# A change to a kernel

A Trainium2 kernel in raw Bass. Each change is traced through the code before it is run; then its result is given, and at the end why.

## The inputs

From the reference program:

~~~python
kernel_name = 'mk_decoder_postln_d4_seqx_r8_9a095b'
~~~

The reference program's inputs, by name, type and shape:

~~~text
x: float32 [16, 128, 128]
ctx_1024: float32 [16, 128, 128]
mask_BxSxS2_ik1: int32 [16, 128, 128]
mask_BxS2_if1: int32 [16, 128]
L0_attn_W_ih: float32 [80, 128]
L0_attn_W_hh: float32 [80, 20]
L0_attn_b_ih: float32 [80]
L0_attn_b_hh: float32 [80]
L0_attn_W_mu: float32 [3, 20]
L0_attn_b_mu: float32 [3]
L0_attn_W_sig: float32 [1, 20]
L0_attn_b_sig: float32 [1]
L0_xattn_Wq: float32 [128, 128]
L0_xattn_bq: float32 [128]
L0_xattn_Wk: float32 [128, 128]
L0_xattn_bk: float32 [128]
L0_xattn_Wv: float32 [128, 128]
L0_xattn_bv: float32 [128]
L0_xattn_Wo: float32 [128, 128]
L0_xattn_bo: float32 [128]
L0_ffn_g_info: float32 [12, 2, 128]
L0_ffn_W_qkv: float32 [128, 384]
L0_ffn_W_proj: float32 [128, 128]
L0_ffn_b_proj: float32 [128]
L1_attn_Wqkv: float32 [384, 128]
L1_attn_bqkv: float32 [384]
L1_attn_Wout: float32 [128, 128]
L1_attn_bout: float32 [128]
L1_attn_gamma: float32 [128]
L1_attn_beta: float32 [128]
L1_xattn_Wq: float32 [128, 128]
L1_xattn_bq: float32 [128]
L1_xattn_Wk: float32 [128, 128]
L1_xattn_bk: float32 [128]
L1_xattn_Wv: float32 [128, 128]
L1_xattn_bv: float32 [128]
L1_ffn_ln1_g: float32 [128]
L1_ffn_ln1_b: float32 [128]
L1_ffn_w1: float32 [512, 128]
L1_ffn_b1: float32 [512]
L1_ffn_ln2_g: float32 [512]
L1_ffn_ln2_b: float32 [512]
L1_ffn_w2: float32 [128, 512]
L1_ffn_b2: float32 [128]
L2_attn_q_w1: float32 [128, 512]
L2_attn_q_b1: float32 [512]
L2_attn_q_w2: float32 [512, 128]
L2_attn_q_b2: float32 [128]
L2_attn_k_w1: float32 [128, 512]
L2_attn_k_b1: float32 [512]
L2_attn_k_w2: float32 [512, 128]
L2_attn_k_b2: float32 [128]
L2_attn_v_w1: float32 [128, 512]
L2_attn_v_b1: float32 [512]
L2_attn_v_w2: float32 [512, 128]
L2_attn_v_b2: float32 [128]
L2_attn_proj_w: float32 [128, 128]
L2_attn_proj_b: float32 [128]
L2_xattn_Wq: float32 [128, 128]
L2_xattn_bq: float32 [128]
L2_xattn_Wk: float32 [128, 128]
L2_xattn_bk: float32 [128]
L2_xattn_Wv: float32 [128, 128]
L2_xattn_bv: float32 [128]
L2_xattn_Wo: float32 [128, 128]
L2_xattn_bo: float32 [128]
L2_ffn_ln1_g: float32 [128]
L2_ffn_ln1_b: float32 [128]
L2_ffn_w1: float32 [512, 128]
L2_ffn_b1: float32 [512]
L2_ffn_ln2_g: float32 [512]
L2_ffn_ln2_b: float32 [512]
L2_ffn_w2: float32 [128, 512]
L2_ffn_b2: float32 [128]
L3_attn_Wq: float32 [128, 128]
L3_attn_bq: float32 [128]
L3_attn_Wk: float32 [128, 8]
L3_attn_bk: float32 [8]
L3_attn_Wv: float32 [128, 8]
L3_attn_bv: float32 [8]
L3_attn_Wo: float32 [128, 128]
L3_attn_bo: float32 [128]
L3_xattn_ln_m_g: float32 [128]
L3_xattn_ln_m_b: float32 [128]
L3_xattn_ln_l_g: float32 [128]
L3_xattn_ln_l_b: float32 [128]
L3_xattn_Wq: float32 [128, 1024]
L3_xattn_Wkv: float32 [128, 2048]
L3_xattn_Wout: float32 [1024, 128]
L3_ffn_Wg: float32 [8, 128]
L3_ffn_W1: float32 [8, 512, 128]
L3_ffn_b1: float32 [8, 512]
L3_ffn_Wo: float32 [128, 256]
L3_ffn_bo: float32 [128]
~~~

## The kernel

This version passes the check below. Parts that the changes do not touch are left out, as marked.

~~~python
import math
from contextlib import ExitStack
import numpy as np
import concourse.bass as bass
from concourse import mybir
F32 = mybir.dt.float32
BF16 = mybir.dt.bfloat16
I32 = mybir.dt.int32
ACT = mybir.ActivationFunctionType
ALU = mybir.AluOpType
AXX = mybir.AxisListType.X
BATCH, TOK, DIM, HEADS = 16, 128, 128, 16
HD = DIM // HEADS
# ... lines 14 to 16 left out
LSTM_H, REG = 20, 5
FF = 512
EXPERTS, XH, XD = 8, 16, 64
# ... lines 20 to 22 left out
REG_ROWS = HEADS * REG
# ... lines 24 to 28 left out
class Columns:
    def __init__(self, *sizes):
        self.at, end = {}, 0
# ... lines 32 to 35 left out
    def __call__(self, name, of=0, width=None):
        a, n = self.at[name]
        return slice(a + of, a + (n if width is None else of + width))
# ... lines 39 to 54 left out
CONST = Columns(("ident", 128), ("rel", 128), ("tri", 128), ("triT", 128), ("causal", 128),
                ("cos", 128), ("sin", 128), ("headmask", HEADS), ("tilemask", 4), ("foldmask", 4), ("blockmask", 128),
                ("regsel", 128), ("notreg", 1), ("regscale", 1), ("minushalf", 16),
                ("step", 128), ("earlier", 64), ("seqmask", BATCH), ("second", 1))
VAUG = slice(0, 512)
ARENA = 11200
ATT = Columns(("kept", 512), ("x", 128), ("c", 128), ("xcT", 128), ("qT", 128), ("kT", 128),
              ("wide", 512), ("P", 2048), ("PT", 2048), ("O", 128), ("OnT", 128), ("r", 128),
              ("m", 16), ("rec", 16), ("stats", 8), ("mv", 4), ("rstd", 1), ("m2", 4),
              ("regq", REG_ROWS))
# ... lines 65 to 69 left out
MLP_TOK = MLP_SEQS * TOK
MLP = Columns(("kept", 512), ("xT", 2 * MLP_TOK), ("G", 6 * FF))
assert MLP.size <= QKV_KEPT
LAT = Columns(("n", 256), ("nT", 256), ("qT", 1024), ("kT", 2048),
              ("V", 2 * XH * XD), ("P", 2048), ("PT", 2048), ("O", 1024), ("r", 128),
              ("m", 16), ("rec", 16), ("stats", 16), ("mv", 4), ("rstd", 4))
MOE = Columns(("sig", 768), ("t", 1024), ("acc", 512), ("accT", 512), ("base", 256), ("r", 256), ("stats", 12), ("mv", 4),
              ("rstd", 2))
MOE_AT = LAT.at["kT"][0]
assert MOE_AT + MOE.size <= LAT.at["PT"][0]
FF1 = Columns(("xn", 128), ("xnT", 128), ("u", FF), ("uT", FF), ("xb", 128), ("r", 128), ("stats", 18), ("mv", 6),
              ("rstd", 3))
assert QKV_KEPT + FF1.size <= ARENA
FF2 = Columns(("h", 128), ("hbT", 64), ("u", FF), ("n", FF), ("nbT", FF // 2), ("xb", 128), ("r", 128), ("stats", 18),
              ("mv", 6), ("rstd", 3), ("peak", 2), ("unit", 2), ("scale", 2), ("back", 2))
assert QKV_KEPT + FF2.size <= ARENA
LIN = Columns(("xT", 128), ("e", 256), ("f", 256), ("wide", 512), ("PT", 1024), ("OT", 512), ("O", 128), ("OnT", 128),
              ("rec", 16), ("xb", 128), ("yg", 128), ("r", 128), ("stats", 12), ("mv", 4), ("rstd", 2))
LIN_AT = QKV_KEPT + 1344
assert LIN_AT + LIN.size <= ARENA
for c in (ATT, MLP, LAT):
    assert c.size <= ARENA
def decoder(nc, x_tok, x_T, ctx_tok, ctx_T, mask, mask_row, w_early, w_late, w_last, w_rest, bias, cols, rows,
            const, out, last=S_MOE):
    ctx = ExitStack()
    with ctx:
        def sb(name, shape, dt=F32):
            return ctx.enter_context(nc.sbuf_tensor(name, shape, dt))
        def sem(name):
            return ctx.enter_context(nc.semaphore(name))
        x_all = sb("x_all", [128, BATCH, DIM])
        xT_all = sb("xT_all", [128, BATCH, TOK])
        ctx_all = xT_all
        ctxT_all = sb("ctxT_all", [128, BATCH, TOK])
        maskadd = sb("maskadd", [128, BATCH, TOK], BF16)
        WA = sb("WA", [128, max(W_EARLY.size, W_LATE.size)])
        WB = sb("WB", [128, W_REST.size])
        bias3 = sb("bias3", [128, 128 * BIAS_COLS], BF16)
        minus_round = sb("minus_round", [128, 1])
        plus_round = sb("plus_round", [128, 1])
        half_b = sb("half_b", [128, 128], BF16)
        R = sb("R", [128, ROWS.size])
        C = sb("C", [128, CONST.size])
        arena = [sb(f"arena{s}", [128, ARENA]) for s in range(2)]
        ident_b = sb("ident_b", [128, 128], BF16)
# ... lines 115 to 120 stand in the diff
        bcols = sb("bcols", [128, COLS.size])
        gates = sb("gates", [LSTM_H, 5, BATCH])
        prod = sb("prod", [LSTM_H, 2, BATCH])
        hid = [sb(f"hid{k}", [128, BATCH]) for k in range(2)]
        mu_cols = sb("mu_cols", [128, 4, BATCH])
        m_cols = [sb(f"m_cols{s}", [128, 128], BF16) for s in range(2)]
        m_rows = [sb(f"m_rows{s}", [128, 128], BF16) for s in range(2)]
        pick_b = sb("pick_b", [128, 4, 128], BF16)
        comb = sb("comb", [128, BATCH, EXPERTS])
        comb_sum = sb("comb_sum", [128, BATCH])
        mrow = sb("mrow", [128, BATCH, TOK], BF16)
        ps = [[ctx.enter_context(nc.psum_tensor(f"ps{s}_{k}", [128, 512], F32)) for k in range(4)]
              for s in range(2)]
        ident = C[:, CONST("ident")]
        def cst(name):
            return C[:, CONST(name)]
        def heads(ap, h=4):
            return ap.rearrange("p (h k) -> p h k", h=h)
        first_in = sem("first_in")
        bias_rows = sem("bias_rows")
        loaded = sem("loaded")
        bias_in = sem("bias_in")
        mask_in = sem("mask_in")
        late_in = sem("late_in")
        rest_in = sem("rest_in")
# ... lines 146 to 151 stand in the diff
        w_mean = sem("w_mean")
        w_tern = sem("w_tern")
        gates_sum = sem("gates_sum")
        gates_tanh = sem("gates_tanh")
        cell_new = sem("cell_new")
        cell_tanh = sem("cell_tanh")
        hid_new = sem("hid_new")
        musig_sum = sem("musig_sum")
        scan_exp = sem("scan_exp")
        scan_out = sem("scan_out")
        scan_ps = sem("scan_ps")
        scan_cols = sem("scan_cols")
        pos_sq = sem("pos_sq")
        pos_w = sem("pos_w")
        pos_masked = sem("pos_masked")
        pos_T = sem("pos_T")
        pos_T_sb = sem("pos_T_sb")
        staged = sem("staged")
        xT_ps = sem("xT_ps")
        xT_sb = sem("xT_sb")
        y_ps = sem("y_ps")
        var_ok = sem("var_ok")
        rstd_ok = sem("rstd_ok")
        qkv_ps = sem("qkv_ps")
        qk_sb = sem("qk_sb")
        v_sb = sem("v_sb")
        s_ps = sem("s_ps")
        pT_sb = sem("pT_sb")
        oT_ps = sem("oT_ps")
        oT_sb = sem("oT_sb")
        o_ps = sem("o_ps")
        o_sb = sem("o_sb")
        on_ps = sem("on_ps")
        on_sb = sem("on_sb")
        q_wide = sem("q_wide")
        m_cut = sem("m_cut")
        mT_ps = sem("mT_ps")
        mT_sb = sem("mT_sb")
        sT_ps = sem("sT_ps")
        y_read = sem("y_read")
        sim_q = sem("sim_q")
        sim_mid = sem("sim_mid")
        sim_rows = sem("sim_rows")
        reg_ps = sem("reg_ps")
        reg_m = sem("reg_m")
        reg_e = sem("reg_e")
# ... lines 198 to 291 left out
        def v_(s, cols, name, of=0, width=None):
            return arena[s][:, cols(name, of, width)]
        def add_bias(out_ap, name, of=0, width=None, stop=True):
            return nc.tensor.matmul(out_ap, ones_b[:, :], bias3[:, BIAS(name, of, width)],
# ... lines 296 to 305 left out
        def rstd(pool, wait_sem, done_sem, run, i, s, cols, n=1, d=0):
            pool.wait_ge(wait_sem, nth(run, i, s + d))
            nc.gpsimd.tensor_tensor(v_(s, cols, "rstd", 0, n), v_(s, cols, "mv", 1, 2 * n - 1)[:, ::2] if n > 1
                                    else v_(s, cols, "mv", 1, 1),
                                    cst("minushalf")[:, 0:n], ALU.pow).then_inc(done_sem, 1)
# ... lines 311 to 317 left out
        def norm(dve, s, cols, dst, src, at=0):
            return nc.vector.tensor_scalar(dst, src, v_(s, cols, "mv", 2 * at, 1),
                                           v_(s, cols, "rstd", at, 1), ALU.subtract, ALU.mult)
        def norm_affine(dve, s, cols, dst, src, gamma, beta, at=0):
# ... lines 322 to 352 left out
        ORDER = (1, 2, 3, 0)
        BIASED = (1, 3)
        WIDE_Q, OT, TURN = 0, 512, 1280
        T_ORDER = (2, 0, 3, 1)
# ... lines 357 to 403 left out
        def satt_pool(pool, sub, kind):
            st = st_run[sub]
            def wides(n):
# ... lines 407 to 416 left out
                nc.gpsimd.tensor_tensor(heads(v_(n % 2, ATT, "P", WIDE_Q, 512)),
                                        src.unsqueeze(1).broadcast_to([128, 4, 128]),
                                        cst("tilemask").unsqueeze(2).broadcast_to([128, 4, 128]),
                                        ALU.mult).then_inc(q_wide, 1)
            def finish(n):
                pool.wait_ge(var_ok, of_run(tail_run[sub], n))
                nc.gpsimd.tensor_tensor(v_(n % 2, ATT, "rstd"), v_(n % 2, ATT, "mv", 1, 1), cst("minushalf")[:, 0:1],
                                        ALU.pow).then_inc(rstd_ok, 1)
            def side(n):
                nc.gpsimd.tensor_scalar(side_of(n), side_T[:, 1, :], cst("seqmask")[:, n:n + 1], None,
# ... lines 427 to 444 left out
        def satt_pe(pe, sub, kind, W, name, bias_name, mask_kind, out_w=384, out_name=None):
            out_name = out_name or name
            a, st = att_run[sub], st_run[sub]
            def rows(t):
                return slice(32 * t, 32 * t + 32)
            def keys_of(n):
                return kept_of(sub, n, 1) if kind == "kept" else v_(n % 2, ATT, "kT")
            def entered(n):
                if sub == S_X0:
                    pe.wait_ge(var_ok, of_run(tail_run[S_LSTM], BATCH - 2 + n))
                elif sub == S_X2 and n == 1:
                    pe.wait_ge(y_read, of_run(st_run[S_SELF2], BATCH - 2))
                elif sub == S_MQA and n == 0:
# ... lines 458 to 465 left out
            def front_qk(n):
# ... lines 467 to 473 left out
                for m, (w, of, src) in enumerate(parts):
                    o = ps[n % 2][1][:, 128 * m:128 * m + 128]
                    nc.tensor.matmul(o, W[:, name_cols(w, of, 128)], src, start=True, stop=False,
                                     skip_group_check=True)
                    mm = nc.tensor.matmul(o, bias3[:, BIAS(w, of, 128)], ones_b[:, :], start=False, stop=True,
                                          skip_group_check=True)
                mm.then_inc(qkv_ps, 1)
            def front_v(n):
                if kind == "kept":
                    return
                o = v_part(sub, n)
                nc.tensor.matmul(o, ctxT_all[:, n, :] if kind == "cross" else v_(n % 2, ATT, "xcT"),
                                 W[:, name_cols(name, 256, 128)], start=True, stop=False, skip_group_check=True)
                add_bias(o, bias_name, 256, 128).then_inc(qkv_ps, 1)
            def scores(n):
                z = n % 2
                pe.wait_ge(q_wide, of_run(st, n))
                if kind == "kept":
                    pe.wait_ge(kept_sb, kept_count(sub, n, 1))
                    if n == 1:
                        pe.wait_ge(kept_sb, kept_count(sub, BATCH - 1, 2))
                else:
                    pe.wait_ge(v_sb, of_run(a, n))
                if sub == S_REG:
                    pe.wait_ge(reg_Tsb, n + 1)
                if n == 0:
                    if sub == S_REG:
                        pe.wait_ge(kept_sb, kept_count(S_REG, 4, 2))
                        pe.wait_ge(y_read, of_run(st_run[S_X0], BATCH - 1))
                    if sub == S_X2:
                        pe.wait_ge(y_read, of_run(st_run[S_SELF2], BATCH - 1))
                elif n == 1:
                    if sub == S_MQA:
                        pe.wait_ge(f_var, LIN_STEPS + F1_STEPS + f2_count(BATCH + F2_R - 1))
                if n > 1:
                    pe.wait_ge(o_sb, of_run(a, n - 2))
                if n > 2:
                    pe.wait_ge(y_read, of_run(st, n - 3))
                for j in range(4):
                    for t in ORDER:
                        mm = nc.tensor.matmul(ps[z][t][:, 128 * j:128 * j + 128],
                                              v_(z, ATT, "P", WIDE_Q + 128 * j, 128)[rows(t), :],
                                              keys_of(n)[rows(t), :], start=j == 0,
                                              stop=mask_kind is None, skip_group_check=True)
                        if mask_kind is None and j == 3:
                            mm.then_inc(s_ps, 1)
                if mask_kind == "sides":
                    pe.wait_ge(side_ok, n + 1)
                    for t in ORDER:
# ... lines 523 to 533 stand in the diff
                if sub == S_REG and n == 0:
                    pe.wait_ge(kept_sb, kept_count(S_REG, BATCH - 1, 2))
                nc.tensor.matmul(ps[(n + 1) % 2][2][:, 0:128], m_cols[n % 2][:, :], ident_b[:, :], start=True,
                                 stop=True, skip_group_check=True).then_inc(mT_ps, 1)
            def scores_T(n):
                s = n % 2
                for t in T_ORDER:
                    nc.tensor.matmul(ps[s][t][:, :], keys_of(n)[rows(t), :], v_(s, ATT, "P", WIDE_Q, 512)[rows(t), :],
                                     start=True, stop=False, skip_group_check=True)
                if mask_kind == "sides":
                    for t in T_ORDER:
# ... lines 545 to 554 stand in the diff
                s = n % 2
                pe.wait_ge(mT_sb, of_run(st, n))
                for j in range(4):
                    for t in banks:
                        mm = nc.tensor.matmul(ps[s][t][:, 128 * j:128 * j + 128], pick_b[rows(t), j, :],
                                              m_rows[s][rows(t), :], start=False, stop=True, skip_group_check=True)
                        if j == 3:
                            mm.then_inc(sT_ps, 1)
            def values(n, banks):
                s = n % 2
                va = own_heads(s)
                for t in banks:
                    if t == T_ORDER[0]:
                        pe.wait_ge(v_sb, of_run(a, n))
                    pe.wait_ge(pT_sb, of_run(a, n, GROUPS, T_ORDER.index(t) + 1))
                    for j in range(4):
                        mm = nc.tensor.matmul(ps[s][2][PAD * j:PAD * (j + 1), t * 128:(t + 1) * 128],
                                              va[:, 4 * t + j, :], v_(s, ATT, "PT", 128 * (4 * t + j), 128),
                                              start=True, stop=True, skip_group_check=True)
                if banks == T_ORDER[2:]:
                    mm.then_inc(oT_ps, 1)
            def heads_T(n):
                s = n % 2
                pe.wait_ge(oT_sb, of_run(a, n))
                for t in range(GROUPS):
                    mm = nc.tensor.transpose(ps[s][3][:, t * 128:(t + 1) * 128],
                                             v_(s, ATT, "P", OT + 128 * t, 128), ident)
                mm.then_inc(o_ps, 1)
            def turned(n):
                pe.wait_ge(o_sb, of_run(a, n))
                to = ps[(n + 1) % 2][0][:, 256:384]
                if sub != S_REG:
                    nc.tensor.transpose(to, v_(n % 2, ATT, "O"), ident).then_inc(on_ps, 1)
                    return
                pe.wait_ge(reg_om, n + 1)
                nc.tensor.matmul(to, v_(n % 2, ATT, "O"), ident, start=True, stop=False, skip_group_check=True)
                nc.tensor.matmul(to, reg_(n, "wide")[0:REG_ROWS, :], cst("regsel")[0:REG_ROWS, :], start=False, stop=True,
                                 skip_group_check=True).then_inc(on_ps, 1)
            def output(n):
                pe.wait_ge(on_sb, of_run(a, n))
                y = ps[(n + 1) % 2][0][:, 384:512]
                nc.tensor.matmul(y, v_(n % 2, ATT, "OnT"), W[:, name_cols(out_name, out_w, 128)], start=True, stop=False,
                                 skip_group_check=True)
                mm = add_bias(y, bias_name, 384, 128) if bias_name else add_bias(y, "reg_out" if sub == S_REG else "self2_out")
                mm.then_inc(y_ps, 1)
            def reg_scores(n):
                pe.wait_ge(side_ok, n + 1)
                pe.wait_ge(reg_q, n // 4 + 1)
                bank = ps[n % 2][1][0:REG_ROWS, 0:128]
                nc.tensor.matmul(bank, reg_rows[:, REG_ROWS * n:REG_ROWS * n + REG_ROWS], keys_of(n), start=True, stop=False,
                                 skip_group_check=True)
                return nc.tensor.matmul(bank, negrow_b[0:32, :], side_of(n)[0:32, :], start=False, stop=True,
                                        skip_group_check=True)
            def reg_keep(k):
# ... lines 609 to 611 left out
                elif k == -1:
# ... lines 613 to 615 left out
            def reg_turn(n):
                pe.wait_ge(reg_e, n + 1)
                nc.tensor.transpose(ps[n % 2][1][:, 128:128 + REG_ROWS], reg_(n, "x")[0:REG_ROWS, :],
                                    ident[0:REG_ROWS, 0:REG_ROWS]).then_inc(reg_T, 1)
            def reg_values(n):
                pe.wait_ge(v_sb, of_run(a, n))
                return nc.tensor.matmul(ps[(n - 1) % 2][1][0:REG_ROWS, 256:384], reg_(n, "c", REG_ROWS),
                                        own_heads(n % 2)[:, :, 0:HD], start=True, stop=True, skip_group_check=True)
            early = T_ORDER if sub == S_MQA else T_ORDER[:2]
            for k in att_steps():
# ... lines 626 to 638 left out
                if has(k):
                    if len(early) < GROUPS:
                        fold_T(k, T_ORDER[2:])
                    values(k, T_ORDER[:2])
# ... lines 643 to 648 left out
                if has(k):
                    values(k, T_ORDER[2:])
# ... lines 651 to 671 left out
        def satt_act(act, sub, kind):
            a, st = att_run[sub], st_run[sub]
            for k in att_steps():
# ... lines 675 to 678 left out
                if sub == S_REG and has(k + 1):
                    act.wait_ge(reg_T, k + 2)
                    nc.scalar.copy(reg_(k + 1, "c", REG_ROWS), ps[(k + 1) % 2][1][:, 128:128 + REG_ROWS]).then_inc(reg_Tsb, 1)
                if has(k):
                    for m, t in enumerate(T_ORDER):
# ... lines 684 to 715 left out
                if sub == S_REG and has(n):
                    act.wait_ge(reg_m, n + 1)
                    nc.scalar.activation(reg_(n, "x")[0:REG_ROWS, :], ps[n % 2][1][0:REG_ROWS, 0:128], ACT.Exp,
                                         bias=reg_(n, "m2", 1)[0:REG_ROWS, :], scale=SCALE,
                                         accum_out=v_(s, ATT, "m2", 1, 1)[0:REG_ROWS, :]).then_inc(reg_e, 1)
# ... lines 721 to 727 left out
        def satt_dve(dve, sub, kind):
            a, st = att_run[sub], st_run[sub]
            def rope(n):
# ... lines 731 to 733 left out
                for dst, at, table in ((qk, 0, "cos"), (turn, 256, "sin")):
                    nc.vector.tensor_tensor(heads(dst, 2), heads(ps[z][1][:, at:at + 256], 2),
                                            cst(table).unsqueeze(1).broadcast_to([128, 2, 128]), ALU.mult)
                dve.drain()
                nc.vector.tensor_tensor(qk, qk, turn, ALU.add).then_inc(qk_sb, 1)
            def maxima(n, of, to):
                z = n % 2
                for m in range(of, to):
                    t = ORDER[m]
                    dve.wait_ge(s_ps, of_run(a, n, GROUPS, m + 1))
                    nc.vector.tensor_reduce(v_(z, ATT, "m", 4 * t, 4), heads(ps[z][t][:, :]), AXX, ALU.max)
            def cut_up(n):
                m = heads(v_(n % 2, ATT, "m"))
# ... lines 747 to 751 left out
            def divided(n):
# ... lines 753 to 758 left out
                to, each = v_(z, ATT, "O").rearrange("p (h d) -> p h d", d=HD), rec.unsqueeze(2).broadcast_to([128, HEADS, HD])
                if sub == S_REG:
                    nc.vector.scalar_tensor_tensor(to, o[:, :, 0:HD], cst("regscale"), each, ALU.mult,
                                                   ALU.mult).then_inc(o_sb, 1)
                    return
                nc.vector.tensor_tensor(to, o[:, :, 0:HD], each, ALU.mult).then_inc(o_sb, 1)
# ... lines 765 to 775 left out
            def reg_masked(n):
                m2 = v_(n % 2, ATT, "m2")
                nc.vector.reciprocal(m2[0:REG_ROWS, 3:4], m2[0:REG_ROWS, 1:2])
                dve.drain()
                nc.vector.scalar_tensor_tensor(reg_(n, "wide")[0:REG_ROWS, :], ps[(n - 1) % 2][1][0:REG_ROWS, 256:384],
                                               m2[0:REG_ROWS, 3:4], cst("blockmask")[0:REG_ROWS, :], ALU.mult,
                                               ALU.mult).then_inc(reg_om, 1)
            def reg_max(n):
                m2 = v_(n % 2, ATT, "m2")
                nc.vector.tensor_reduce(m2[0:REG_ROWS, 2:3], ps[n % 2][1][0:REG_ROWS, 0:128], AXX, ALU.max)
                dve.drain()
                nc.vector.tensor_scalar(m2[0:REG_ROWS, 0:1], m2[0:REG_ROWS, 2:3], -SCALE, None, ALU.mult).then_inc(reg_m, 1)
# ... lines 788 to 800 left out
                if has(k - 2):
                    normed(k - 2)
                if has(k + 1):
                    maxima(k + 1, 2, 4)
                    cut_up(k + 1)
                if sub == S_REG and k + 1 < BATCH:
                    dve.wait_ge(reg_ps, k + 3)
                    if has(k + 1):
                        reg_masked(k + 1)
                    if has(k + 2):
                        reg_max(k + 2)
        xt_run = {S_X0: 0, S_X1: 1, S_X2: 2, S_MQA: 3, S_LAT: 4}
        staged_run = {S_LSTM: 0, S_X1: 1}
        att_run = {S_X0: 0, S_REG: 1, S_SELF2: 2, S_X2: 3, S_MQA: 4}
        qkv_run = {S_X0: 0, S_X2: 1, S_MQA: 2}
        qk_run = {S_X0: 0, S_X2: 1, S_MQA: 2}
        st_run = {S_X0: 0, S_REG: 1, S_SELF2: 2, S_X2: 3, S_MQA: 4}
        kept_run = {S_REG: 0, S_SELF2: 1}
        mid_run = {S_LSTM: 0, S_LAT: 1}
        tail_run = {S_LSTM: 0, S_X0: 1, S_REG: 2, S_X1: 3, S_SELF2: 4, S_X2: 5,
                    S_MQA: 6, S_LAT: 7, S_MOE: 8}
        def name_cols(name, of=0, width=None):
            c = W_EARLY if name in W_EARLY.at else W_REST if name in W_REST.at else W_LATE
            return c(name, of, width)
        def loads(sp):
            sp.dma_start(bias_cols[:, :], bias).then_inc(bias_in, 16)
            sp.dma_start(WA[:, 0:164], w_early[:, 0:164]).then_inc(first_in, 16)
            sp.dma_start(C[:, :], const).then_inc(first_in, 16)
            sp.dma_start(xT_all[:, :, :], x_T).then_inc(first_in, 16)
            sp.wait_ge(bias_cut, 1)
            sp.wait_ge(rows_zero, 1)
            for k in range(3):
                sp.dma_start(bias3[k:k + 1, 0:LSTM_BIAS], bias_parts[0:LSTM_ROWS, k, :]).then_inc(bias_rows, 16)
            sp.dma_start(R[:, :], rows).then_inc(loaded, 16)
            sp.dma_start(WA[:, W_EARLY("ff1_up", 0, 2 * FF)], w_early[:, W_EARLY("ff1_up", 0, 2 * FF)]).then_inc(loaded, 16)
            sp.dma_start(WB[:, :], w_rest).then_inc(loaded, 16)
            sp.dma_start(x_all[:, :, :], x_tok).then_inc(loaded, 16)
            sp.dma_start(bcols[:, :], cols).then_inc(rest_in, 16)
            sp.dma_start(arena[1][:, 0:2048].bitcast(I32), mask).then_inc(mask_in, 16)
            sp.dma_start(arena[1][0:1, 2048:4096].bitcast(I32), mask_row).then_inc(mask_in, 16)
            sp.wait_ge(rows_zero, 2)
            for k in range(3):
                sp.dma_start(bias3[k:k + 1, LSTM_BIAS:], bias_parts[LSTM_ROWS:128, k, :]).then_inc(rest_in, 16)
            sp.dma_start(ctxT_all[:, :, :], ctx_T).then_inc(rest_in, 16)
            a, b = 164, W_EARLY.at["ff1_up"][0]
# ... lines 846 to 851 stand in the diff
        TERN = (("ff1_up", 0), ("ff1_down", 1), ("ff2_up", 2), ("ff2_down", 3))
        def W_of(name, of=0, width=None):
            return (WA if name in W_EARLY.at or name in W_LATE.at else WB)[:, name_cols(name, of, width)]
        SUMS = (0, 96)
        def abs_act(act, n):
            if n == 0:
                act.wait_ge(loaded, 16 * loads_early)
            (name, k), half = TERN[n // 2], n % 2
            nc.scalar.activation(abs_out[:, 256 * half:256 * half + 256], W_of(name, 256 * half, 256), ACT.Abs,
                                 accum_out=small[:, SUMS[half] + k:SUMS[half] + k + 1])
            act.drain()
            act.sem_inc(w_sum, 1)
        def mean_pe(pe):
            pe.wait_ge(w_sum, 2 * len(TERN))
            for half, at in enumerate(SUMS):
                mm = nc.tensor.matmul(ps[1][1][:, 0:4], ones_f[:, :], small[:, at:at + 4], start=half == 0, stop=half == 1)
            mm.then_inc(w_mean, 1)
        def start_dve(dve):
            nc.vector.memset(ones_f[:, :], 1.0)
            nc.vector.memset(ones_b[:, :], 1.0)
            for k in range(2):
                nc.vector.memset(hid[k][:, :], 0.0)
            nc.vector.memset(gates[:, :, :], 0.0)
            nc.vector.memset(half_b[:, :], 0.5)
            nc.vector.memset(minus_round[:, :], -ROUND)
            nc.vector.memset(plus_round[:, :], ROUND)
            for s in range(2):
                nc.vector.memset(m_cols[s][:, :], 0.0)
            dve.wait_ge(bias_in, 16)
            hi, mid, lo = (bias_parts[:, k, :] for k in range(3))
            b = bias_cols[:, :]
            nc.vector.tensor_copy(hi, b)
            dve.drain()
            nc.vector.tensor_tensor(b, b, hi, ALU.subtract)
            dve.drain()
            nc.vector.tensor_copy(mid, b)
            dve.drain()
            nc.vector.tensor_tensor(lo, b, mid, ALU.subtract).then_inc(bias_cut, 1)
            dve.wait_ge(first_in, 16 * loads_first)
# ... lines 891 to 897 stand in the diff
            nc.vector.tensor_scalar(hh[:, 60:80], hh[:, 60:80], 0.5, None, ALU.mult)
            nc.vector.tensor_scalar(ms, ms, 0.5, None, ALU.mult)
            dve.drain()
            dve.sem_inc(const_b, 1)
        def mean_dve(dve, n):
            mean, inv, back = small[:, 4:8], small[:, 8:12], small[:, 12:16]
            if n == 0:
                g = R[:, ROWS("g_query")]
                nc.vector.tensor_tensor(gsq[:, :], g, g, ALU.mult)
                return
            dve.drain()
            if n == 1:
                nc.vector.tensor_reduce(small[:, 16:32], gsq[:, :].rearrange("p (h d) -> p h d", d=HD), AXX, ALU.add)
            elif n == 2:
                dve.wait_ge(w_mean, 1)
                nc.vector.tensor_scalar(mean, ps[1][1][:, 0:4], 1.0 / (DIM * FF), 1e-5, ALU.mult, ALU.max)
            elif n == 3:
                nc.vector.reciprocal(inv, mean)
            else:
                nc.vector.reciprocal(back, inv).then_inc(w_mean, 1)
        ones_f = arena[0][:, KEPT_END:KEPT_END + 128]
        bias_cols = arena[1][:, 4096:4096 + BIAS_COLS]
        bias_parts = arena[1][:, 4352:4352 + (3 * BIAS_COLS + 1) // 2].bitcast(BF16)[:, 0:3 * BIAS_COLS].rearrange(
            "p (k n) -> p k n", k=3)
        gsq = arena[1][:, 8192:8320]
        abs_out = arena[1][:, 8320:8320 + FF]
        sim_all = arena[0][:, KEPT_END + 128:KEPT_END + 640].rearrange("p (a b h) -> p a b h", a=2, b=BATCH)
        pos4 = arena[0][:, KEPT_END + 640:KEPT_END + 704].rearrange("p (a b) -> p a b", a=4)
        sides = arena[0][:, KEPT_END + 704:KEPT_END + 960].rearrange("p (s t c) -> p s t c", s=2, t=4)
        side_T = arena[0][:, KEPT_END + 960:KEPT_END + 1088].bitcast(BF16).rearrange("p (s q) -> p s q", s=2)
        reg_rows = arena[1][:, KEPT_END:KEPT_END + BATCH * REG_ROWS]
        sim_y = arena[1][:, KEPT_END + 1280:KEPT_END + 1536]
        sim_z = arena[1][:, KEPT_END + 1536:KEPT_END + 1792]
        def start_pool(pool):
            bias_words, mrow_words = bias3[:, :].bitcast(I32), mrow[:, :, :].rearrange("p b k -> p (b k)").bitcast(I32)
            nc.gpsimd.memset(bias_words[:, 0:128], 0).then_inc(rows_zero, 1)
            pool.wait_ge(bias_cut, 1)
            nc.gpsimd.memset(bias_words[:, 128:], 0).then_inc(rows_zero, 1)
            nc.gpsimd.memset(mrow_words, 0)
            pool.wait_ge(mask_in, 32)
            step = 14
            def gap():
                nonlocal step
                step += 1
                pool.wait_ge(hid_new, step)
            m32, m32_row = arena[1][:, 0:2048].bitcast(I32), arena[1][0:1, 2048:4096].bitcast(I32)
            for b in range(BATCH):
                gap()
                nc.gpsimd.tensor_scalar(maskadd[:, b, :], m32[:, TOK * b:TOK * b + TOK], 0.0, NEG, ALU.is_equal, ALU.mult)
# ... lines 947 to 952 left out
            nc.gpsimd.tensor_tensor(small[:, 32:48], small[:, 16:32], cst("minushalf"), ALU.pow)
# ... lines 954 to 956 left out
            nc.gpsimd.tensor_tensor(g3, g3, small[:, 32:48].unsqueeze(2).broadcast_to([128, HEADS, HD]), ALU.mult)
            for name, k in TERN:
                rounded = {2: tern_up[:, :], 3: tern_down[:, :, :].rearrange("p a d -> p (a d)")}.get(k, abs_out[:, :])
                def quarters(f):
                    pool.drain()
                    for q in range(4):
                        gap()
                        c = slice(128 * q, 128 * q + 128)
# ... lines 965 to 1029 left out
        def lstm_pe(pe):
# ... lines 1031 to 1053 left out
            for g in range(TOK):
# ... lines 1055 to 1066 left out
                elif HALF <= k < HALF + 4 and it + 1 < TOK // STEPS:
# ... lines 1068 to 1092 left out
        def lstm_dve(dve):
# ... lines 1094 to 1112 left out
            nc.vector.tensor_tensor(z, ms_bank[0:BATCH, :].rearrange("p (t n) -> p t n", n=4),
                                    R[0:BATCH, ROWS("mu_b")].unsqueeze(1).broadcast_to([BATCH, TOK, 4]), ALU.add)
# ... lines 1115 to 1119 left out
            nc.vector.tensor_tensor(scan_t[:, 2, :], scan_t[:, 2, :], cst("step")[0:BATCH, :], ALU.mult)
# ... lines 1121 to 1155 left out
        def pos_act(act):
            def front(i, d):
                for s in range(2):
# ... lines 1159 to 1161 left out
                    nc.scalar.activation(v_(s, ATT, "P", 0, 128), cst("rel"), ACT.Square,
# ... lines 1163 to 1187 left out
        def pos_dve(dve):
            def front(i, d):
                for s in range(2):
                    dve.wait_ge(pos_w, nth(0, i, s + d))
                    nc.vector.tensor_tensor(v_(s, ATT, "P", 128, 128), v_(s, ATT, "P", 0, 128), cst("tri"),
# ... lines 1193 to 1298 left out
        def sim_product(pool, g):
# ... lines 1300 to 1302 left out
            nc.gpsimd.tensor_tensor(heads(sim_(g, "dot")), heads(sim_(g, "q")),
                                    R[:, ROWS("g_query")].unsqueeze(1).broadcast_to([128, 4, 128]),
                                    ALU.mult).then_inc(sim_dot, 1)
        def reg_queries(pool, g):
            pool.wait_ge(kept_sb, 3 * g + 1)
            q = arena[g // 2][:, QKV_KEPT + 1536 * (g % 2):QKV_KEPT + 1536 * (g % 2) + 512]
            nc.gpsimd.tensor_tensor(
                reg_rows[:, 4 * REG_ROWS * g:4 * REG_ROWS * (g + 1)].rearrange("p (b h r) -> p b h r", b=4, h=HEADS),
                heads(q)[:, :, 0:REG].unsqueeze(2).broadcast_to([128, 4, HEADS, REG]),
                cst("headmask").unsqueeze(1).unsqueeze(3).broadcast_to([128, 4, HEADS, REG]),
# ... lines 1313 to 1322 left out
        def sim_dve(dve):
# ... lines 1324 to 1375 left out
            notreg = cst("notreg")
# ... lines 1377 to 1386 left out
            for side in range(2):
                nc.vector.tensor_copy(sides[:, side, :, :],
                                           pos4[:, 2 * side:2 * side + 2, :].rearrange("p a b -> p (a b)").unsqueeze(1)
                                           .broadcast_to([128, 4, 32]))
# ... lines 1391 to 1498 left out
        def f1_(n, name, of=0, width=None):
            c = FF1(name, of, width)
# ... lines 1501 to 1505 left out
        def ff1_pool(pool):
# ... lines 1507 to 1510 left out
            for k in f1_steps():
# ... lines 1512 to 1515 left out
                nc.gpsimd.tensor_tensor(f1_(k, "rstd", 0, taken), f1_(k, "mv", 1, 2 * taken - 1)[:, ::2],
                                        cst("minushalf")[:, 0:taken], ALU.pow).then_inc(f_rstd, 1)
# ... lines 1518 to 1608 left out
        def f2_(n, name, of=0, width=None):
            c = FF2(name, of, width)
# ... lines 1611 to 1617 left out
        def ff2_pool(pool):
            for k in f2_steps():
                if k < BATCH + F2_R:
                    taken = 1 if k < 0 else 2 if k < F2_R else 3
                    pool.wait_ge(f_var, LIN_STEPS + F1_STEPS + f2_count(k))
                    nc.gpsimd.tensor_tensor(f2_(k, "rstd", 0, taken), f2_(k, "mv", 1, 2 * taken - 1)[:, ::2],
                                            cst("minushalf")[:, 0:taken], ALU.pow).then_inc(f_rstd, 1)
# ... lines 1625 to 1755 left out
        def lin_(n, name, of=0, width=None):
            c = LIN(name, of, width)
# ... lines 1758 to 1771 left out
        def lin_pool(pool):
            for k in lin_steps():
                n = k + 1
                if seq(n):
                    pool.wait_ge(lin_f, n + 1)
                    nc.gpsimd.tensor_tensor(heads(lin_(n, "wide")),
                                            lin_(n, "f", 0, 128).unsqueeze(1).broadcast_to([128, 4, 128]),
                                            cst("tilemask").unsqueeze(2).broadcast_to([128, 4, 128]),
# ... lines 1780 to 1785 left out
                if a < b:
                    pool.wait_ge(f_var, lin_count(k))
                    nc.gpsimd.tensor_tensor(lin_(k, "rstd", a, b - a), lin_(k, "mv", 2 * a + 1, 2 * (b - a) - 1)[:, ::2],
                                            cst("minushalf")[:, 0:b - a], ALU.pow).then_inc(f_rstd, 1)
# ... lines 1790 to 1792 left out
        def lin_pe(pe):
            def rows(t):
                return slice(32 * t, 32 * t + 32)
            def scores(n):
                pe.wait_ge(lin_wide, n + 1)
                for t in DVE_BANKS + ACT_BANKS:
                    mm = nc.tensor.matmul(s_bank[t][:, :], lin_(n, "f", 128, 128)[rows(t), :], lin_(n, "wide")[rows(t), :],
# ... lines 1800 to 1802 left out
                for t in ACT_BANKS:
                    nc.tensor.matmul(heads(s_bank[t][:, :]), causal_b[:, :],
                                     ident_b[:, :].unsqueeze(1).broadcast_to([128, 4, 128]), start=False, stop=True,
# ... lines 1806 to 1811 left out
            def project(n):
# ... lines 1813 to 1817 left out
                for of in (0, 128):
                    o = qkv_bank[:, of:of + 128]
                    nc.tensor.matmul(o, W_of("lin", of, 128), xT, start=True, stop=False, skip_group_check=True)
                    nc.tensor.matmul(o, bias3[:, BIAS("lin", of, 128)], ones_b[:, :], start=False, stop=True,
# ... lines 1822 to 1899 left out
        def lin_dve(dve):
            o_heads = o_bank[:, :].rearrange("p (h d) -> p h d", d=PAD)
            for k in lin_steps():
# ... lines 1903 to 1916 left out
                if seq(k):
                    for m, t in enumerate(DVE_BANKS):
                        dve.wait_ge(lin_s, len(DVE_BANKS) * k + m + 1)
                        nc.vector.tensor_tensor(heads(lin_PT(t)), heads(s_bank[t][:, :]),
                                                cst("triT").unsqueeze(1).broadcast_to([128, 4, 128]),
# ... lines 1922 to 1937 left out
                if seq(o):
                    nc.vector.tensor_tensor(lin_(o, "O").rearrange("p (h d) -> p h d", d=HD), o_heads[:, :, 0:HD],
                                            lin_(o, "rec").unsqueeze(2).broadcast_to([128, HEADS, HD]),
# ... lines 1941 to 2046 left out
        def lat_pool(pool):
            def shares(i, s, d, u):
                z = (s + d) % 2
                for x in range(2):
                    pool.wait_ge(l_rec, nth(0, i, s + d, 8, 2 * u + x + 1))
                    p = P_of(z, u, x).rearrange("p (j k) -> p j k", j=2)
                    nc.gpsimd.tensor_tensor(p, p, v_(z, LAT, "rec", 4 * u + 2 * x, 2).unsqueeze(2).broadcast_to([128, 2, 256]),
# ... lines 2054 to 2088 left out
        def lat_pe(pe):
# ... lines 2090 to 2113 left out
            def scores(i, s, d, u):
# ... lines 2115 to 2121 left out
                for j in range(2):
                    for x in range(2):
                        rows = slice(XD * x, XD * x + XD)
                        mm = nc.tensor.matmul(score_bank(u, x)[:, 256 * j:256 * j + 256],
                                              v_(z, LAT, "qT", 128 * (2 * u + j), 128)[rows, :], kT[rows, 2 * u + j, :],
# ... lines 2127 to 2160 left out
            def front_0(i, s, d, first=False):
# ... lines 2162 to 2165 left out
                elif not first:
# ... lines 2167 to 2395 left out
        moe_xT = maskadd[:, :, :].rearrange("p b k -> p (b k)").bitcast(F32)
# ... lines 2397 to 2492 left out
        def moe_dve(dve):
# ... lines 2494 to 2499 left out
            def each(ap):
                return ap.unsqueeze(2).broadcast_to([128, 4, EXPERTS])
            def route(g, piece):
                c = comb[:, 4 * g:4 * g + 4, :]
                c2 = c.rearrange("p b e -> p (b e)")
                mine = by_seq(p).unsqueeze(3).broadcast_to(cube)
                other = by_seq(p).unsqueeze(2).broadcast_to(cube)
# ... lines 2507 to 2514 left out
                elif piece == 2:
                    nc.vector.tensor_tensor(by_seq(l), by_seq(l), each(top), ALU.subtract).then_inc(gate_sub, 1)
                elif piece == 3:
# ... lines 2518 to 2521 left out
                elif piece == 4:
                    nc.vector.tensor_reduce(top, by_seq(p), AXX, ALU.add)
                elif piece == 5:
                    nc.vector.reciprocal(top, top)
                elif piece == 6:
                    nc.vector.tensor_tensor(by_seq(p), by_seq(p), each(top), ALU.mult)
                elif piece == 7:
                    nc.vector.tensor_tensor(eq, other, mine, ALU.is_equal)
                elif piece == 8:
                    nc.vector.tensor_tensor(gt, other, mine, ALU.is_gt)
                elif piece == 9:
                    early = cst("earlier").rearrange("p (e f) -> p e f", e=EXPERTS).unsqueeze(1).broadcast_to(cube)
                    nc.vector.tensor_tensor(eq, eq, early, ALU.mult)
                elif piece == 10:
                    nc.vector.tensor_tensor(gt, gt, eq, ALU.add)
                elif piece == 11:
                    nc.vector.tensor_reduce(rank, gt.rearrange("p b e f -> p (b e) f"), AXX, ALU.add)
                elif piece == 12:
                    nc.vector.scalar_tensor_tensor(p, rank, 1.5, p, ALU.is_lt, ALU.mult)
                elif piece == 13:
                    nc.vector.tensor_reduce(top, by_seq(p), AXX, ALU.add)
                elif piece == 14:
                    nc.vector.tensor_scalar(top, top, 1e-9, None, ALU.add)
                elif piece == 15:
                    nc.vector.reciprocal(top, top)
                elif piece == 16:
# ... lines 2548 to 2600 left out
        def moe_pool(pool):
            def finish(n):
                pool.wait_ge(var_ok, of_run(tail_run[S_MOE], n))
                nc.gpsimd.tensor_tensor(moe_("rstd", n, 1), moe_("mv", n, 2)[:, 1:2], cst("minushalf")[:, 0:1],
# ... lines 2605 to 2623 left out
        def _(sp):
            loads(sp)
            if on(S_LAT):
                sp.wait_ge(seq_done, all_done + BATCH * S_SELF2)
                sp.dma_start(WA[:, 0:W_LATE.size], w_late).then_inc(late_in, 16)
                sp.dma_start(ctx_all[:, :, :], ctx_tok).then_inc(late_in, 16)
            sp.wait_ge(rest_in, 16 * loads_rest)
            if on(S_MOE):
                half = EXPERTS * FF // 2
                sp.wait_ge(late_in, 32)
                sp.wait_ge(seq_done, all_done + BATCH * S_X2)
                sp.dma_start(ctxT_all[:, :, :].rearrange("p b t -> p (b t)"), w_last[:, half:2 * half]).then_inc(late_in, 16)
                sp.wait_ge(seq_done, all_done + BATCH * S_MQA)
                sp.dma_start(WB[:, 0:half], w_last[:, 0:half]).then_inc(late_in, 16)
                sp.dma_start(WB[:, half:half + EXPERTS], w_last[:, 2 * half:]).then_inc(late_in, 16)
            for n in (7, 13, 15):
                at = {7: 0, 13: 8, 15: 14}[n]
                sp.wait_ge(seq_done, ready(last + 1, n))
                sp.dma_start(out[:, at:n + 1, :], x_all[:, at:n + 1, :]).then_inc(stored, 16)
            sp.wait_ge(stored, 48)
# ... lines 2644 to 2674 left out
        def _(pe):
# ... lines 2676 to 2679 left out
            if on(S_X0):
                satt_pe(pe, S_X0, "cross", WA, "x0", "x0", "full")
# ... lines 2682 to 2698 left out
            if on(S_MQA):
                satt_pe(pe, S_MQA, "self", WB, "mqa", "mqa", "causal")
# ... lines 2701 to 2763 left out
def constants():
# ... lines 2765 to 2769 left out
    row = p.astype(np.float32)
# ... lines 2771 to 2774 left out
    put("causal", np.where(p[None, :] <= p[:, None], 0.0, BIG))
# ... lines 2776 to 2786 left out
    r = np.arange(REG_ROWS)
# ... lines 2788 to 2791 left out
    put("minushalf", np.full((128, 16), -0.5))
    put("step", np.broadcast_to((row + 1) / np.float32(TOK), (128, 128)))
    put("seqmask", p[:, None] % BATCH == np.arange(BATCH)[None, :])
    put("second", (p[:, None] // BATCH) % 2 == 1)
    e = np.arange(EXPERTS)
    put("earlier", np.broadcast_to((e[None, :] < e[:, None]).reshape(1, -1), (128, 64)))
    return c
def kernel(**inputs):
# ... lines 2800 to 2850 left out
    rows = np.concatenate([
# ... lines 2852 to 2855 left out
    arrays = {
# ... lines 2857 to 2861 left out
        "bias": bias.reshape(128, BIAS_COLS), "cols": cols.reshape(COLS.size, 128).T, "rows": np.repeat(rows[None], 128, 0),
# ... lines 2863 to 2873 left out
~~~

## The check

Each version is built for the chip and then run in the instruction-level simulator with its race detector on. The run must end, and the outputs must be finite and agree with the reference within bounds. A version can fail by a data race, a semaphore race, a deadlock, NaN or inf, wrong values, a read of memory that it has not written, or a refusal by the build. The simulator fills memory that was never written with NaN and refuses most reads of bytes that still belong to an earlier tile.

## Change 1, to the kernel above

~~~diff
--- before.py
+++ after.py
@@ -115,6 +115,8 @@
         causal_b = sb("causal_b", [128, 128], BF16)
         ones_b = sb("ones_b", [128, 128], BF16)
         negrow_b = sb("negrow_b", [128, REG_ROWS], BF16)
+        causal_4 = sb("causal_4", [128, 4, 128], BF16)
+        ident_4 = sb("ident_4", [128, 4, 128], BF16)
         tern_up = sb("tern_up", [128, FF], BF16)
         tern_down = sb("tern_down", [128, 4, DIM], BF16)
         small = sb("small", [128, 112])
@@ -146,6 +148,8 @@
         stored = sem("stored")
         seq_done = sem("seq_done")
         const_b = sem("const_b")
+        const_cast = sem("const_cast")
+        fours_in = sem("fours_in")
         bias_cut = sem("bias_cut")
         rows_zero = sem("rows_zero")
         w_sum = sem("w_sum")
@@ -523,11 +527,21 @@
                         nc.tensor.matmul(heads(ps[z][t][:, :]), side_T[rows(t), 0, :],
                                          side_of(n)[rows(t), :].unsqueeze(1).broadcast_to([32, 4, 128]), start=False,
                                          stop=True, skip_group_check=True).then_inc(s_ps, 1)
+                elif mask_kind == "causal":
+                    if n == 0:
+                        pe.wait_ge(fours_in, 512)
+                    for b in range(4):
+                        for t in ORDER:
+                            mm = nc.tensor.matmul(heads(ps[z][t][:, :])[:, :, 32 * b:128], ident_4[rows(t), b, :],
+                                                  causal_4[rows(t), b, 32 * b:128].unsqueeze(1).broadcast_to(
+                                                      [32, 4, 128 - 32 * b]), start=False, stop=b == 3,
+                                                  skip_group_check=True)
+                            if b == 3:
+                                mm.then_inc(s_ps, 1)
                 elif mask_kind is not None:
                     for t in ORDER:
-                        r = (maskadd[:, n:n + 1, :].broadcast_to([128, 4, 128])
-                             if mask_kind == "full" else causal_b[:, :].unsqueeze(1).broadcast_to([128, 4, 128]))
-                        nc.tensor.matmul(heads(ps[z][t][:, :]), ident_b[:, :], r, start=False, stop=True,
+                        nc.tensor.matmul(heads(ps[z][t][:, :]), ident_b[:, :],
+                                         maskadd[:, n:n + 1, :].broadcast_to([128, 4, 128]), start=False, stop=True,
                                          skip_group_check=True).then_inc(s_ps, 1)
             def maxima_T(n):
                 pe.wait_ge(m_cut, of_run(st, n))
@@ -545,10 +559,15 @@
                         nc.tensor.matmul(heads(ps[s][t][:, :]), side_of(n)[rows(t), :],
                                          side_T[rows(t), 0, :].unsqueeze(1).broadcast_to([32, 4, 128]), start=False,
                                          stop=False, skip_group_check=True)
+                elif mask_kind == "causal":
+                    for b in range(4):
+                        for t in T_ORDER:
+                            nc.tensor.matmul(heads(ps[s][t][:, :])[:, :, 32 * b:32 * b + 32], causal_4[rows(t), b, :],
+                                             ident_b[rows(t), rows(t)].unsqueeze(1).broadcast_to([32, 4, 32]),
+                                             start=False, stop=False, skip_group_check=True)
                 elif mask_kind is not None:
-                    l = causal_b[:, :] if mask_kind == "causal" else maskadd[:, n, :]
                     for t in T_ORDER:
-                        nc.tensor.matmul(heads(ps[s][t][:, :]), l,
+                        nc.tensor.matmul(heads(ps[s][t][:, :]), maskadd[:, n, :],
                                          ident_b[:, :].unsqueeze(1).broadcast_to([128, 4, 128]), start=False,
                                          stop=False, skip_group_check=True)
             def fold_T(n, banks):
@@ -846,6 +865,12 @@
             sp.dma_start(WA[:, a:b], w_early[:, a:b]).then_inc(rest_in, 16)
             a = W_EARLY.at["mlp_up"][0]
             sp.dma_start(WA[:, a:W_EARLY.size], w_early[:, a:]).then_inc(rest_in, 16)
+            sp.wait_ge(const_cast, 1)
+            for t in range(4):
+                for b in range(4):
+                    to, of = slice(32 * t, 32 * t + 32), slice(32 * b, 32 * b + 32)
+                    sp.dma_start(causal_4[to, b, :], causal_b[of, :]).then_inc(fours_in, 16)
+                    sp.dma_start(ident_4[to, b, :], ident_b[of, :]).then_inc(fours_in, 16)
         loads_first, loads_early, loads_rest = 3, 4, 7
         LSTM_BIAS = LSTM_ROWS * BIAS_COLS
         ABS_FROM, MEAN_AT, MEAN_FROM = 16, 25, 26
@@ -891,7 +916,7 @@
             nc.vector.tensor_copy(ident_b[:, :], ident)
             nc.vector.tensor_copy(causal_b[:, :], cst("causal"))
             nc.vector.tensor_copy(pick_b[:, :, :], cst("foldmask").unsqueeze(2).broadcast_to([128, 4, 128]))
-            nc.vector.tensor_copy(negrow_b[:, :], cst("second").broadcast_to([128, REG_ROWS]))
+            nc.vector.tensor_copy(negrow_b[:, :], cst("second").broadcast_to([128, REG_ROWS])).then_inc(const_cast, 1)
             ih, hh, ms = W_of("ih"), W_of("hh"), W_of("musig")
             nc.vector.tensor_scalar(ih[:, 0:60], ih[:, 0:60], 0.5, None, ALU.mult)
             nc.vector.tensor_scalar(hh[:, 0:60], hh[:, 0:60], 0.25, None, ALU.mult)
~~~

### Trace

1. Hunks in order.
   - Two SBUF tensors, `causal_4` and `ident_4`, each [128, 4, 128] BF16.
   - Two semaphores, `const_cast` and `fours_in`.
   - `scores`: a "causal" branch with 16 K=32 matmuls into `ps[z][t]` replaces 4 K=128 matmuls. It adds a wait on `fours_in` at 512 and moves the `s_ps` increments to b == 3.
   - `scores_T`: a "causal" branch with 16 K=32 matmuls into 32-column pieces of `ps[s][t]`.
   - `loads`: a wait on `const_cast`, then SBUF-to-SBUF DMAs that fill the two tensors.
   - `start_dve`: the `negrow_b` copy now increments `const_cast`.

2. Space. Each new tensor takes 4 * 128 * 2 = 1024 bytes per partition, 2048 in all. The known large pieces include the arenas at 2 * 11200 * 4 = 89600 bytes, `x_all`, `xT_all` and `ctxT_all` at 8192 each, and `maskadd` and `mrow` at 4096 each. The sizes of `W_EARLY`, `W_LATE`, `W_REST`, `ROWS` and `BIAS_COLS` are left out, so the total cannot be formed. The growth is small. Two semaphores are added to the printed names; part of that list is also left out.

3. Contents of the new tensors. For t and b, `causal_4[to, b, :]` takes `causal_b[of, :]` with `to` = 32t..32t+31 and `of` = 32b..32b+31. So partition 32t+i, slot b, holds row 32b+i of the mask, and `ident_4` holds the matching identity row. For t = 0, b = 0 the source is rows 0–31; for t = 1, b = 2 rows 64–95 go to partitions 32–63; for t = 3, b = 3 rows 96–127 go to partitions 96–127. Together the 16 pairs cover all 128 partitions and 4 slots, so no NaN remains there.

4. DMA legality. Source and destination are both 32 partitions by 128 contiguous bf16, the same dtype, with partitions in dim 0. No cast occurs, so the SP queue is allowed. Each copy has 32 short runs, far under any descriptor bound.

5. The `fours_in` count. 4 * 4 * 2 = 32 DMAs times 16 is 512. The only printed wait on it asks for 512, the full total. The Trainium skill (DMA: Bandwidth & Descriptors) warns that intermediate values of a shared semaphore do not tell which transfer landed. Here no intermediate value is used, so the mixing of increments does not matter.

6. Does `const_cast` cover the casts that the DMAs read? The DVE order is `tensor_copy(ident_b...)`, `tensor_copy(causal_b...)`, `tensor_copy(pick_b...)`, then `tensor_copy(negrow_b...)` with `.then_inc(const_cast, 1)`. No drain stands between them. The increment fires on completion of the fourth copy. The VectorE page of the Trainium skill warns that a following DVE op may read stale bytes without a semaphore; that concerns a successor which starts before its predecessor's tail lands. The DMA starts only after the successor has completed, and the TensorE page calls the DVE queue strict FIFO. Between the `causal_b` copy and the increment stand a 512-element copy and an 80-element copy. On a single in-order datapath, completion of the last means that the earlier writes have passed through. The nearby `const_b` uses `drain` and then `sem_inc`, which is more cautious, so this remains the thinnest link.

7. Deadlock. SP reaches `sp.wait_ge(const_cast, 1)` after issuing all its loads. DVE needs `bias_in` at 16 and `first_in` at 48, both issued first on SP. SP also waits for `bias_cut`, which DVE gives before its `first_in` wait, and `rows_zero` at 2, which Pool gives after `bias_cut`. No arrow points back from the new wait. The remaining SP work (`w_late`, stores) starts after it but needs `seq_done` much later anyway.

8. Values in `scores`. The printed caller is `satt_pe(pe, S_MQA, "self", WB, "mqa", "mqa", "causal")`. The output row is the query. `causal` is 0 where key <= query and BIG elsewhere. For block b the product is the sum over i of ident[32b+i, q] * causal[32b+i, k], which gives causal[q, k] for q in block b and 0 for other q.
   - b = 0: columns 0..127 of each head, width 128.
   - b = 2: columns 64..127, width 64.
   - b = 3: columns 96..127, width 32.

   Omitted columns k < 32b for rows of block b have k < q, where the mask is 0. Output [128, 4, 128-32b] matches rhs [32, 4, 128-32b] broadcast; at b = 0 it is 512 columns, one bank. The sum equals the old mask exactly.

9. Values in `scores_T`. The output row is the key, columns the query. `causal_4[rows(t), b, :]` as the stationary operand with the 32×32 identity `ident_b[rows(t), rows(t)]` gives out[k, j] = causal[32b+j, k], written at columns 32b..32b+31 of each head. Four b values cover all 128 queries once. The diagonal block at partitions 32t is a true identity, and both operands start at 32t.

10. PSUM rules. Do different row tiles write one bank? Tile t always writes `ps[..][t]`, and its score matmuls use `rows(t)` too, so among these K=32 matmuls each bank has one row tile; the fold also uses `pick_b[rows(t), j, :]`. In `scores` the `start=j == 0` matmul clears the bank, j = 1..3 overwrite their columns, and the mask matmuls with `start=False` add onto set bits. In `scores_T` one `start=True` matmul covers 512 columns before the mask. `stop=b == 3` covers only the last columns, but `last_mm` has no effect on the chip and `skip_group_check=True` is given.

11. `s_ps`. The inner loop at b == 3 runs t = 1, 2, 3, 0 and increments once per bank: four per sequence, in the order `maxima` reads (`ORDER[m]`, count m + 1). When bank 1's increment fires, its b = 0..2 matmuls precede it, and TensorE matmuls complete in program order. PE then touches banks 2, 3, 0 while DVE reads bank 1, so no collision. The count per n is still 4.

12. Is `fours_in` awaited before every read? The wait sits at n == 0 in `scores`, ahead of its first mask matmul, and later reads share the PE queue. `scores_T(0)` needs the rotated front and maxima path that follows `scores(0)`; the driver lines are partly left out, but the maxima for sequence 0 come from those scores. The DMAs have long finished by S_MQA.

13. Other uses: the linear attention still reads `causal_b` and `ident_b` directly, and the "full" branch keeps `maskadd`. No printed line rewrites the two sources after their casts, so the DMA reads meet no later write there.

14. Weighing. Shapes, mask algebra, counts and banks agree. The riskiest access is the DMA read of `causal_b` and `ident_b`, closed by `.then_inc(const_cast, 1)` on a later copy of the same FIFO engine; if that were judged insufficient, it would appear as a data race. The unformed space total is a lesser doubt. The forecast is a pass.

Verdict before the run: it passes the check (chance of passing: 77 in 100).

### Result

The version passed the check. It also gave the right result on a Trainium2 chip.

## Why change 1 passed

A near version failed with a data race:

~~~text
PsumBankConflict: PSUM bank conflict (core 0): PE WRITE(ps0_2) and the earlier PE WRITE(ps0_2) both use PSUM bank 2, partitions 0-31, and nothing orders them: the earlier instruction is PE instruction #916 and engine PE is only synchronized with PE instructions through #904. PSUM collision: two Tensor Engine matmuls from different row tiles (stationary operands at SBUF partitions 64 and 96, tiling mode 32x128) write the same PSUM bank quadrant (partitions 0-127 and 0-127) without ordering. The PE array runs different row tiles of one tiling mode concurrently; on trn2 this is NRT error 1004 (PSUM_COLLISION) at 4 or more fp32 columns per matmul and silently wrong sums at 1-2 columns.
[cut]
~~~

From that version to this one (the hunks that bear on the fault; 2 others are left out):

~~~diff
--- before.py
+++ after.py
@@ -116,4 +116,6 @@
         ones_b = sb("ones_b", [128, 128], BF16)
         negrow_b = sb("negrow_b", [128, REG_ROWS], BF16)
+        causal_4 = sb("causal_4", [128, 4, 128], BF16)
+        ident_4 = sb("ident_4", [128, 4, 128], BF16)
         tern_up = sb("tern_up", [128, FF], BF16)
         tern_down = sb("tern_down", [128, 4, DIM], BF16)
@@ -524,9 +528,19 @@
                                          side_of(n)[rows(t), :].unsqueeze(1).broadcast_to([32, 4, 128]), start=False,
                                          stop=True, skip_group_check=True).then_inc(s_ps, 1)
+                elif mask_kind == "causal":
+                    if n == 0:
+                        pe.wait_ge(fours_in, 512)
+                    for b in range(4):
+                        for t in ORDER:
+                            mm = nc.tensor.matmul(heads(ps[z][t][:, :])[:, :, 32 * b:128], ident_4[rows(t), b, :],
+                                                  causal_4[rows(t), b, 32 * b:128].unsqueeze(1).broadcast_to(
+                                                      [32, 4, 128 - 32 * b]), start=False, stop=b == 3,
+                                                  skip_group_check=True)
+                            if b == 3:
+                                mm.then_inc(s_ps, 1)
                 elif mask_kind is not None:
                     for t in ORDER:
-                        r = (maskadd[:, n:n + 1, :].broadcast_to([128, 4, 128])
-                             if mask_kind == "full" else causal_b[:, :].unsqueeze(1).broadcast_to([128, 4, 128]))
-                        nc.tensor.matmul(heads(ps[z][t][:, :]), ident_b[:, :], r, start=False, stop=True,
+                        nc.tensor.matmul(heads(ps[z][t][:, :]), ident_b[:, :],
+                                         maskadd[:, n:n + 1, :].broadcast_to([128, 4, 128]), start=False, stop=True,
                                          skip_group_check=True).then_inc(s_ps, 1)
             def maxima_T(n):
@@ -546,12 +560,15 @@
                                          side_T[rows(t), 0, :].unsqueeze(1).broadcast_to([32, 4, 128]), start=False,
                                          stop=False, skip_group_check=True)
+                elif mask_kind == "causal":
+                    for b in range(4):
+                        for t in T_ORDER:
+                            nc.tensor.matmul(heads(ps[s][t][:, :])[:, :, 32 * b:32 * b + 32], causal_4[rows(t), b, :],
+                                             ident_b[rows(t), rows(t)].unsqueeze(1).broadcast_to([32, 4, 32]),
+                                             start=False, stop=False, skip_group_check=True)
                 elif mask_kind is not None:
-                    l = causal_b[:, :] if mask_kind == "causal" else maskadd[:, n, :]
-                    for d in range(4):
-                        for t in T_ORDER:
-                            q = rows((t + d) % 4)
-                            nc.tensor.matmul(heads(ps[s][t][:, :])[:, :, q], l[q, :],
-                                             ident_b[q, q].unsqueeze(1).broadcast_to([32, 4, 32]), start=False,
-                                             stop=False, skip_group_check=True)
+                    for t in T_ORDER:
+                        nc.tensor.matmul(heads(ps[s][t][:, :]), maskadd[:, n, :],
+                                         ident_b[:, :].unsqueeze(1).broadcast_to([128, 4, 128]), start=False,
+                                         stop=False, skip_group_check=True)
             def fold_T(n, banks):
                 s = n % 2
@@ -849,4 +866,10 @@
             a = W_EARLY.at["mlp_up"][0]
             sp.dma_start(WA[:, a:W_EARLY.size], w_early[:, a:]).then_inc(rest_in, 16)
+            sp.wait_ge(const_cast, 1)
+            for t in range(4):
+                for b in range(4):
+                    to, of = slice(32 * t, 32 * t + 32), slice(32 * b, 32 * b + 32)
+                    sp.dma_start(causal_4[to, b, :], causal_b[of, :]).then_inc(fours_in, 16)
+                    sp.dma_start(ident_4[to, b, :], ident_b[of, :]).then_inc(fours_in, 16)
         loads_first, loads_early, loads_rest = 3, 4, 7
         LSTM_BIAS = LSTM_ROWS * BIAS_COLS
~~~

The easiest place to break was the PSUM bank: splitting a K=128 mask matmul into K=32 pieces makes each piece run in a row tile given by its operands' SBUF partitions. For the causal mask pieces, the passing code keeps one row tile per bank. In `scores_T` the mask writes `ps[s][t]` from `causal_4[rows(t), b, :]` and `ident_b[rows(t), rows(t)]`; in `scores` from `ident_4[rows(t), b, :]` and `causal_4[rows(t), b, ...]`. The score matmuls of that bank also use `rows(t)`. `causal_4`, filled by 16 of the 32 DMAs (the other 16 fill `ident_4`), exists to bring every mask block onto partitions 32t.

The near version sliced the mask in place: `q = rows((t + d) % 4)` with `l[q, :]`, written to `ps[s][t]`. For bank 2, d = 0 uses partitions 64 and d = 1 uses 96, the two row tiles the message names on `ps0_2`, in mode 32x128, likely that pair. Nothing orders them.

The rule stands in the message and on the Trainium skill's PSUM page: different row tiles may not access one bank at the same time, and software must order them. The message gives chip error 1004; no chip run of the near version is shown.

The trace in hindsight. The forecast was right. Step 10 decided it: "each bank has one row tile" is exactly what the near version lacked. Recounts hold: 32 DMAs times 16 is 512, and four `s_ps` increments per sequence. The result settles step 2's unformed space total, since the build accepted the tensors, and, for the simulator, step 6's doubt about `const_cast` without a drain; the chip run gave the right values but proves no ordering there. Step 12 rested partly on left-out driver lines and on the guess that "The DMAs have long finished by S_MQA"; the wait at 512 in `scores(0)` makes that timing unnecessary.

To carry over. When a K=128 matmul is split into K=32 pieces that accumulate in one PSUM bank, check that all the pieces, and the other unordered K=32 matmuls into that bank, take their operands from the same 32 SBUF partitions.
